# A change to a kernel

A Trainium2 kernel in Tile for eight cores. Each change is traced through the code before it is run; then its result is given, and at the end why.

## The inputs

From the reference program:

~~~python
kernel_name = 'mk_hybrid_d1_jaxref_r8_488964'
~~~

The reference program's inputs, by name, type and shape, before any split over the cores:

~~~text
L0_attn_a_x: bfloat16 [8, 256, 128]
L0_attn_a_Wq: bfloat16 [128, 128]
L0_attn_a_Wk: bfloat16 [128, 128]
L0_attn_a_Wv: bfloat16 [128, 128]
L0_attn_a_Wo: bfloat16 [128, 128]
L0_attn_a_bo: bfloat16 [128]
L0_attn_b_Wqkv: bfloat16 [384, 128]
L0_attn_b_bqkv: bfloat16 [384]
L0_attn_b_Wo: bfloat16 [128, 128]
L0_attn_b_bo: bfloat16 [128]
L0_ffn_router_w: bfloat16 [16, 128]
L0_ffn_bias: bfloat16 [16]
L0_ffn_gate_w: bfloat16 [16, 128, 128]
L0_ffn_up_w: bfloat16 [16, 128, 128]
L0_ffn_down_w: bfloat16 [16, 128, 128]
L0_ffn_sh_gate_w: bfloat16 [128, 256]
L0_ffn_sh_up_w: bfloat16 [128, 256]
L0_ffn_sh_down_w: bfloat16 [256, 128]
~~~

## The kernel

This version passes the check below.

~~~python
import numpy as np
import concourse.bass as bass
import concourse.tile as tile
from concourse import mybir
F32 = mybir.dt.float32
BF = mybir.dt.bfloat16
HF = mybir.dt.float16
ALU = mybir.AluOpType
ACT = mybir.ActivationFunctionType
AX = mybir.AxisListType
ET = mybir.EngineType
EXPS = "natural_log_exp_and_others"
SILUS = "silu_and_others"
ATT_ORDER = (
    "pkm:2 pqm:3 pk:4 k2v pq:6 q2a pv:6 k0v qua q0a q1p p1_10:7|p1_9:2 kua rr10 vba q3p p1_0:3|p1_2:5 "
    "p1_11:4 rr9 cp0 k3p cp2 rr11 k1p p1_8:6|p1_3:7 cp3 rr8 p1_1:3|p1_15:2 cp1 p1_7:5|p1_4:4 rr15 mt20:7 "
    "cp7 ma20w cp4 la0 p1_14:6|p1_5:3 cp5 rr14 p2_8:2|p1_6:5 ex8 p2_10:7|p2_9:4 lb0 ex9 mt31:3 lc0 cp6 "
    "ma31h lr0 p1_12:6|p2_11:2 p2_15:4 ex10 la1 ex11 mt00:3 p2_14:5 ma00w ex15 lb1 ex14 lc1 p2_2:7|p2_1:2 "
    "lr1 ex2 p1_13:3|p2_3:4 rr12 av10 ex1 mt10:5 p2_0:7 ma10w ex3 rr13 ex0 p2_6:6|p2_7:2|p2_4:5 mt30:4 "
    "ex6 p2_5:3 ma30h ex7 av2 ex4 ex5 p2_12:7|p2_13:6 av7 av9 av0 av6 ex12 av1 av4 av5 av15 ex13 av11 av3 "
    "av8 av12 av14 av13 "
).split()
FIRST = int(next(x for x in ATT_ORDER if x[:3] == "p1_").split(":")[0][3:]) // 4
FOLDS = sorted({x[2:4] for x in ATT_ORDER if x[:2] == "ma"})
NPIECE = 4
RS8 = float(1.0 / np.sqrt(8.0))
LAST_DOWN = 8
MOE_ORDER = (
    "pl:1 h5:2 tanh h1:3 silu5 u3:4 s2 h2:5 prA prB h3:6 silu1 red u1:7 mx0 u8:1 mx1 sc sk0 silu3 h6:2 sk1 "
    "h7:3 e0 e1 wv0 uc1 wv1 u2:6 tt3 silu2 ttp1 u6:7 rec silu6 u5:4 c41 c40 u7:5 tt2 uc5 cbt:2 tt6 uc7 ttp5 "
    "u0:6 silu7 g23v h0:4 h4:5 g22v uc8 h8:7 g26v ttp7 u4:3 silu4 g21v d2 d3 silu8 g25v d6 tt4 uc0 d5 ttp8 d1 "
    "g27v silu0 g24v d7 ttv0 d4 g28v d0 d8 "
).split()
def input_shard_spec():
    return {"L0_attn_a_x": (("core_a", "core_b", "hbm"), None, None)}
def _consts():
    import ml_dtypes
    p = np.arange(128)
    ident = np.eye(128, dtype=np.float32)
    causal = (np.arange(64)[None, :] >= (p % 64)[:, None]).astype(np.float32)
    blk = np.zeros((128, 16, 9), np.float32)
    blk[p, p // 8, :] = 1.0
    sel = (np.arange(16)[None, :] == (p % 32)[:, None]).astype(np.float32)
    hm = (((p // 8) % 4)[:, None] == np.arange(4)[None, :]).astype(np.float32)
    er = ((p % 32)[:, None] == (8 * ((np.arange(4) + 1) % 4))[None, :]).astype(np.float32)
    bfc = np.concatenate([ident, causal, blk.reshape(128, 144), sel], axis=1).astype(ml_dtypes.bfloat16)
    fc = np.concatenate([hm, hm / np.sqrt(8.0), er], axis=1).astype(np.float32)
    return bfc, fc
def kernel(tc, ins, outs):
    nc = tc.nc
    out = outs[0]
    V, S, G, T = nc.vector, nc.scalar, nc.gpsimd, nc.tensor
    bfc_np, fc_np = _consts()
    bfc_d = nc.inline_tensor(bfc_np, name="bfc")
    fc_d = nc.inline_tensor(fc_np, name="fcst")
    with tc.sbuf_pool(name="w", bufs=1) as wp, tc.sbuf_pool(name="act", bufs=1) as ap, tc.sbuf_pool(
        name="roll", bufs=4
    ) as rp, tc.psum_pool(name="ps", bufs=1) as pp:
        every = wp.tile([128, 8, 256], BF, name="every")
        res = pp.tile([128, 512], F32, tag="res", name="res")
        def bank(i, name, dt=F32):
            return pp.tile([128, 512 if dt == F32 else 1024], dt, tag=f"b{i}", name=name)
        dma = nc.sync.dma_start
        x0 = wp.tile([128, 2, 128], BF, name="x0")
        dma(x0[:], ins["L0_attn_a_x"][0].rearrange("(p c) d -> p c d", c=2))
        wa = wp.tile([128, 4, 128], BF, name="wa")
        bfc = wp.tile([128, 352], BF, name="bfc_s")
        dma(bfc[:], bfc_d[:])
        for i, k in ((1, "Wk"), (0, "Wq"), (2, "Wv"), (3, "Wo")):
            dma(wa[:, i, :], ins["L0_attn_a_" + k][:, :])
        ident = bfc[:, 0:128]
        causal = bfc[:, 128:192]
        blk = bfc[:, 192:336]
        sel = bfc[:, 336:352]
        fcst = wp.tile([128, 12], F32, name="fcst_s")
        dma(fcst[:], fc_d[:])
        hm = fcst[:, 0:4]
        hms = fcst[:, 4:8]
        er = fcst[:, 8:12]
        bo = wp.tile([1, 2, 128], BF, name="bo_s")
        dma(bo[:, 0, :], ins["L0_attn_a_bo"][:].unsqueeze(0))
        rw = wp.tile([16, 128], BF, name="rw")
        dma(rw[:], ins["L0_ffn_router_w"][:, :])
        rb = wp.tile([128, 16], BF, name="rb")
        dma(rb[:], ins["L0_ffn_bias"][:].unsqueeze(0).to_broadcast([128, 16]))
        gw = wp.tile([128, 18, 128], BF, name="gw")
        uw = wp.tile([128, 18, 128], BF, name="uw")
        dw = wp.tile([128, 18, 128], BF, name="dw")
        for t, k in ((gw, "sh_gate_w"), (uw, "sh_up_w")):
            dma(t[:, 0:2, :].rearrange("p e f -> p (e f)"), ins["L0_ffn_" + k][:, :])
        dma(dw[:, 0:2, :], ins["L0_ffn_sh_down_w"].rearrange("(e d) f -> d e f", e=2))
        wb = wp.tile([128, 4, 128], BF, name="wb")
        def experts(hf):
            sl = slice(2 + 8 * hf, 10 + 8 * hf)
            for t, k in ((gw, "gate_w"), (uw, "up_w")):
                dma(t[:, sl, :], ins["L0_ffn_" + k][8 * hf : 8 * hf + 8].rearrange("e d f -> d e f"))
            dma(
                dw[:, sl, :].rearrange("p (q k) d -> p q k d", q=2),
                ins["L0_ffn_down_w"][8 * hf : 8 * hf + 8].rearrange("e f d -> (e f) d").rearrange("(q p k) d -> p q k d", q=2, k=4),
            )
        dma(wb[:, 0:3, :], ins["L0_attn_b_Wqkv"].rearrange("(t p) i -> p t i", p=128))
        bqr = wp.tile([1, 384], BF, name="bqr")
        dma(
            bqr[:].rearrange("p (c h d) -> p c h d", c=3, h=16),
            ins["L0_attn_b_bqkv"].rearrange("(h c d) -> c h d", h=16, c=3, d=8).unsqueeze(0),
        )
        dma(wb[:, 3, :], ins["L0_attn_b_Wo"][:, :])
        experts(0)
        experts(1)
        dma(bo[:, 1, :], ins["L0_attn_b_bo"][:].unsqueeze(0))
        with tc.manual_schedule(engines={ET.PE, ET.Activation, ET.DVE, ET.Pool}):
            S.preload_act_table_set(EXPS)
            zer = wp.tile([128, 256], HF, name="zer")
            G.memset(zer[:], 0.0)
            eps = wp.tile([128, 1], F32, name="eps")
            G.memset(eps[:], 1e-5)
            one1 = wp.tile([1, 128], BF, name="one1")
            G.memset(one1[:], 1.0)
            va = wp.tile([128, 2, 16, 9], HF, name="va")
            G.memset(va[:], 1.0)
            identh = wp.tile([128, 128], HF, name="identh")
            vb = wp.tile([128, 2, 16, 9], HF, name="vb")
            Mj = {f: wp.tile([128, 2, 128], HF, name="M" + f) for f in FOLDS}
            rt = {}
            junk = {}
            def warm_bank(i):
                junk[0] = bank(i, "junk")
            def warm(n, w=256):
                for _ in range(n):
                    T.matmul(junk[0][:, 0:w], zer[:, 0:128], zer[:, 0:w], start=True, stop=True, skip_group_check=True)
            def late_memsets():
                G.memset(vb[:], 1.0)
                for f in FOLDS:
                    G.memset(Mj[f][:], 0.0)
                for tag in "bd":
                    rt[tag] = dict(
                        gs=ap.tile([128, 2, 8], F32, name="gs" + tag),
                        sm=ap.tile([128, 2, 17], F32, name="smk" + tag),
                        sc=ap.tile([128, 2, 17], F32, name="sc" + tag),
                    )
                    G.memset(rt[tag]["gs"][:], -1e30)
                    G.memset(rt[tag]["sm"][:], 1e30)
                    G.memset(rt[tag]["sc"][:], 2e-20)
            def layernorm(x, tag, banks, jb, natural=False, mid=None, post=None, fill=(0, 0, 0)):
                st = ap.tile([128, 2, 6], F32, name="st" + tag)
                mv = ap.tile([128, 2, 2], F32, name="mv" + tag)
                rs = ap.tile([128, 2], F32, name="rs" + tag)
                xc = ap.tile([128, 2, 128], HF, name="xc" + tag)
                xn = ap.tile([128, 2, 128], HF, name="xn" + tag)
                xT = ap.tile([128, 256], HF, name="xT" + tag)
                warm_bank(jb)
                for c in range(2):
                    V.bn_stats(st[:, c, :], x[c])
                for c in range(2):
                    V.bn_aggr(mv[:, c, :], st[:, c, :])
                S.activation(rs[:], mv[:, :, 1], ACT.Ln, bias=eps[:])
                S.activation(rs[:], rs[:], ACT.Exp, scale=-0.5)
                if post is not None:
                    post()
                for c in range(2):
                    V.tensor_scalar(xc[:, c, :], x[c], mv[:, c, 0:1], None, op0=ALU.subtract)
                if mid is not None:
                    mid()
                warm(fill[0])
                pt = [bank(banks[c], f"xt{c}", HF) for c in range(2)]
                for c in range(2):
                    V.tensor_scalar(xn[:, c, :], xc[:, c, :], rs[:, c : c + 1], None, op0=ALU.mult)
                    T.transpose(pt[c][:, 0:128], xn[:, c, :], identh[:])
                    warm(fill[1 + c])
                for c in range(2):
                    dst = xT[:].rearrange("p (t c) -> p c t", c=2)[:, c, :] if natural else xT[:, c * 128 : c * 128 + 128]
                    V.tensor_copy(dst, pt[c][:, 0:128])
                return xT
            resc = [res[:, 0:128], res[:, 128:256]]
            waT = wp.tile([128, 512], BF, name="waT")
            warm_bank(7)
            warm(8)
            pw = bank(1, "pw", BF)
            def wa_t(i):
                T.transpose(pw[:, i * 128 : i * 128 + 128], wa[:, i, :], ident)
            def a_mid():
                G.tensor_copy(identh[:], ident)
                wa_t(1)
                wa_t(0)
                S.copy(waT[:, 0:256], pw[:, 0:256])
            xT = layernorm([x0[:, 0, :], x0[:, 1, :]], "a", (2, 3), 7, natural=True, mid=a_mid, fill=(2, 0, 1))
            wa_t(2)
            T.matmul(res[:, 0:256], ident, x0[:].rearrange("p c d -> p (c d)"), start=True, stop=False, skip_group_check=True)
            S.copy(waT[:, 256:384], pw[:, 256:384])
            pk, pq, pvv = bank(4, "pk"), bank(5, "pq"), bank(6, "pv")
            T.matmul(pk[:, 0:256], waT[:, 128:256], xT[:], start=True, stop=True)
            T.matmul(pq[:, 0:256], waT[:, 0:128], xT[:], start=True, stop=True)
            for c in range(2):
                T.matmul(pvv[:, c * 128 : c * 128 + 128], xT[:, c * 128 : c * 128 + 128], waT[:, 256:384], start=True, stop=True)
            wa_t(3)
            T.matmul(
                res[:, 0:256].rearrange("p (c d) -> p c d", c=2),
                one1[:],
                bo[:, 0:1, :].to_broadcast([1, 2, 128]),
                start=False,
                stop=False,
                skip_group_check=True,
            )
            warm(4)
            rk = ap.tile([128, 256], HF, name="rk")
            ek = ap.tile([128, 256], HF, name="ek")
            mq = ap.tile([128, 256], HF, name="mq")
            eq = ap.tile([128, 256], HF, name="eq")
            kT = ap.tile([128, 256], HF, name="kTa")
            qT = ap.tile([128, 256], HF, name="qTa")
            ktok = ap.tile([128, 2, 128], HF, name="ktok")
            km = ap.tile([128, 4, 256], HF, name="km")
            S.activation(rk[:], pk[:, 0:256], ACT.Relu, scale=-1.0)
            V.tensor_scalar(mq[:], pq[:, 0:256], 0.0, None, op0=ALU.min)
            S.activation(ek[:], rk[:], ACT.Exp, scale=-1.0)
            S.activation(eq[:], mq[:], ACT.Exp)
            V.scalar_tensor_tensor(kT[:], pk[:, 0:256], 0.0, ek[:], op0=ALU.max, op1=ALU.add)
            V.scalar_tensor_tensor(qT[:], pq[:, 0:256], 0.0, eq[:], op0=ALU.max, op1=ALU.add)
            S.copy(waT[:, 384:512], pw[:, 384:512])
            S.activation(km[:, 3, :], kT[:], ACT.Identity, scale=hm[:, 3:4])
            for j in range(3):
                V.tensor_scalar(km[:, j, :], kT[:], hm[:, j : j + 1], None, op0=ALU.mult)
            pkt = bank(2, "pkt", HF)
            for c in range(2):
                T.transpose(pkt[:, c * 128 : c * 128 + 128], kT[:, c * 128 : c * 128 + 128], identh[:])
            warm(2)
            S.copy(ktok[:].rearrange("p c d -> p (c d)"), pkt[:, 0:256])
            S.copy(va[:, :, :, 0:8], pvv[:, 0:256].rearrange("p (c h d) -> p c h d", c=2, d=8))
            sbt = (3, 4, 5, 1)
            sbanks = [bank(sbt[b], f"sb{b}") for b in range(4)]
            sm = [ap.tile([128, 8, 64], HF, name=f"sm{b}") for b in range(4)]
            def scores(c):
                for j in (0, 1, 3, 2):
                    for par in range(2):
                        t0 = c * 128 + par * 64
                        for b in (3, 0, 2, 1):
                            T.matmul(
                                sbanks[b][64 * par : 64 * par + 64, (c * 4 + j) * 64 : (c * 4 + j) * 64 + 64],
                                km[32 * b : 32 * b + 32, j, t0 : t0 + 64],
                                qT[32 * b : 32 * b + 32, t0 : t0 + 64],
                                start=True,
                                stop=True,
                            )
            scores(0)
            scores(1)
            pst = bank(6, "pst")
            va2 = va[:].rearrange("p c h e -> p c (h e)")
            T.matmul(pst[:, 0:144], ktok[0:64, 0, :], va2[0:64, 0, :], start=True, stop=True)
            T.matmul(pst[:, 144:288], ktok[:, 0, :], va2[:, 0, :], start=True, stop=True)
            T.matmul(pst[:, 288:432], ktok[:, 0, :], va2[:, 0, :], start=True, stop=False)
            T.matmul(pst[:, 288:432], ktok[0:64, 1, :], va2[0:64, 1, :], start=False, stop=True)
            stt = ap.tile([128, 3, 144], HF, name="stt")
            smr = ap.tile([128, 4, 8, 64], HF, name="smr")
            cm4 = causal.unsqueeze(1).to_broadcast([128, 4, 64])
            def sbv(b, c):
                return sbanks[b][:, c * 256 : c * 256 + 256].rearrange("p (j e) -> p j e", j=4)
            def sbcopy(b, c):
                S.copy(smr[:, b, 4 * c : 4 * c + 4, :], sbv(b, c))
            def mask(eng, b, c, raw):
                src = smr[:, b, 4 * c : 4 * c + 4, :] if raw else sbv(b, c)
                eng.tensor_tensor(sm[b][:, 4 * c : 4 * c + 4, :], src, cm4, op=ALU.mult)
            def rows_of(par):
                return slice(64 * par, 64 * par + 64)
            def inter(c, par):
                T.matmul(
                    pav[c][par][rows_of(par), 0:144],
                    qT[:, c * 128 + par * 64 : c * 128 + par * 64 + 64],
                    stt[:, c * 2 + par - 1, :],
                    start=False,
                    stop=True,
                    skip_group_check=True,
                )
            def av_heads(b, c, first):
                for j in range(4):
                    h = 4 * b + j
                    for par in range(2):
                        T.matmul(
                            pav[c][par][rows_of(par), h * 9 : h * 9 + 9],
                            sm[b][rows_of(par), c * 4 + j, :],
                            va[rows_of(par), c, h, :],
                            start=(first and j == 0),
                            stop=True,
                            skip_group_check=True,
                        )
            for c in range(2):
                sbcopy(3, c)
                sbcopy(2, c)
                sbcopy(1, c)
            mask(V, 0, 0, False)
            mask(G, 3, 0, True)
            mask(V, 0, 1, False)
            mask(V, 2, 0, True)
            mask(V, 1, 0, True)
            V.tensor_tensor(
                stt[:],
                pst[:, 0:432].rearrange("p (c e) -> p c e", c=3),
                blk.unsqueeze(1).to_broadcast([128, 3, 144]),
                op=ALU.mult,
            )
            mask(G, 3, 1, True)
            mask(V, 2, 1, True)
            mask(V, 1, 1, True)
            den = ap.tile([128, 2, 16], F32, name="den")
            oa = ap.tile([128, 2, 16, 8], HF, name="oa")
            oT = ap.tile([128, 256], HF, name="oTa")
            pav = []
            pvs = []
            ot = {}
            def den_ops(c):
                for par in range(2):
                    r = rows_of(par)
                    V.tensor_scalar(den[r, c, :], pvs[c][par][r, :, 8], 1e-5, None, op0=ALU.add)
            def oa_ops(c):
                for par in range(2):
                    r = rows_of(par)
                    V.tensor_tensor(
                        oa[r, c], pvs[c][par][r, :, 0:8], den[r, c, :].unsqueeze(2).to_broadcast([64, 16, 8]), op=ALU.mult
                    )
                ot[c] = bank((2, 7)[c], f"ot{c}", HF)
                T.transpose(ot[c][:, 0:128], oa[:, c].rearrange("p h d -> p (h d)"), identh[:])
            for c in range(2):
                pav.append([bank((2, 3)[c], f"pav{c}0"), bank((7, 5)[c], f"pav{c}1")])
                pvs.append([pav[c][par][:, 0:144].rearrange("p (h e) -> p h e", h=16) for par in range(2)])
            for b, c in ((0, 0), (2, 0), (3, 0), (1, 0), (0, 1)):
                av_heads(b, c, b == 0)
            inter(0, 1)
            av_heads(2, 1, False)
            av_heads(3, 1, False)
            inter(1, 0)
            inter(1, 1)
            av_heads(1, 1, False)
            warm_bank(6)
            warm(1)
            den_ops(0)
            V.reciprocal(den[:, 0, :], den[:, 0, :])
            oa_ops(0)
            den_ops(1)
            V.reciprocal(den[:, 1, :], den[:, 1, :])
            V.tensor_copy(oT[:, 0:128], ot[0][:, 0:128])
            wbT = wp.tile([128, 512], BF, name="wbT")
            rwT = wp.tile([128, 16], BF, name="rwT")
            pwb = bank(4, "wtb", BF)
            for i in range(4):
                T.transpose(pwb[:, i * 128 : i * 128 + 128], wb[:, i, :], ident)
            T.transpose(pwb[:, 512:528], rw[:], ident[0:16, 0:16])
            warm(3)
            oa_ops(1)
            V.tensor_copy(oT[:, 128:256], ot[1][:, 0:128])
            S.copy(
                wbT[:, 0:384].rearrange("p (c h d) -> p c h d", c=3, d=8),
                pwb[:, 0:384].rearrange("p (h c d) -> p c h d", c=3, d=8),
            )
            S.copy(wbT[:, 384:512], pwb[:, 384:512])
            S.copy(rwT[:], pwb[:, 512:528])
            late_memsets()
            rb2 = wp.tile([128, 2, 16], F32, name="rb2")
            for c in range(2):
                G.tensor_scalar(rb2[:, c, :], rb[:], 2.0, 3.0, op0=ALU.mult, op1=ALU.add)
            warm(2)
            oTc = oT[:].rearrange("p (t c) -> p c t", c=2)
            for c in range(2):
                T.matmul(resc[c], oTc[:, c, :], waT[:, 384:512], start=False, stop=True, skip_group_check=True)
            wbm = wp.tile([128, 2, 128], BF, name="wbm")
            G.memset(wbm[:], 0.0)
            bqm = wp.tile([1, 2, 128], BF, name="bqm")
            G.memset(bqm[:], 0.0)
            for t, d in ((wbm, wbT[:, 0:256]), (bqm, bqr[:, 0:256])):
                dv = t[:].rearrange("p c (b j e) -> p c b j e", b=4, j=4)[:, :, :, FIRST, :]
                sv = d.rearrange("p (c b j e) -> p c b j e", c=2, b=4, j=4)[:, :, :, FIRST, :]
                G.tensor_copy(dv, sv)
            G.memset(bqm[:].rearrange("p c (b j e) -> p c b j e", b=4, j=4)[:, 1, :, (FIRST + 1) % 4, 0:1], 1.0)
            zc = wp.tile([128, 1], F32, name="zc")
            G.memset(zc[:], 0.0)
            zcol = zc[:]
            def moe(tag, mid, fill):
                R = rt[tag]
                xT = layernorm(resc, "m" + tag, (6, 7), 5, mid=mid, post=lambda: S.preload_act_table_set(SILUS), fill=fill)
                ph, pu, aa, gg, gc, us = {}, {}, {}, {}, {}, {}
                def w_of(w, i, k):
                    if i == 0:
                        return w[:, k, :]
                    lo = 2 + 4 * ((i - 1) // 2)
                    kk = 2 * ((i - 1) % 2) + k
                    return w[:, lo : lo + 4, :].rearrange("p e f -> p (e f)")[:, kk::4]
                def h_mm(i, bk):
                    ph[i] = bank(bk[0], "ph")
                    for k in range(2):
                        T.matmul(ph[i][:, k * 256 : k * 256 + 256], w_of(gw, i, k), xT[:], start=True, stop=True)
                def u_mm(i, bk):
                    pu[i] = bank(bk[0], "pu")
                    for k in range(2):
                        T.matmul(pu[i][:, k * 256 : k * 256 + 256], w_of(uw, i, k), xT[:], start=True, stop=True)
                def silu(i):
                    aa[i] = rp.tile([128, 512], HF, name="a_silu", bufs=9)
                    S.activation(aa[i][:], ph[i][:], ACT.Silu)
                def u_copy(i):
                    us[i] = rp.tile([128, 512], HF, name="u_act", bufs=8)
                    S.copy(us[i][:], pu[i][:])
                def tt(i, eng):
                    gg[i] = rp.tile([128, 512], HF, name="g_act", bufs=9)
                    eng.tensor_tensor(gg[i][:], aa[i][:], (us[i] if i in us else pu[i])[:], op=ALU.mult)
                pcb, cb = {}, {}
                def cb_t(bk):
                    t = bank(bk[0], "pcb", HF)
                    for q in range(4):
                        pcb[q] = t[:, q * 256 : q * 256 + 256]
                        for c in range(2):
                            for j in range(4):
                                T.transpose(
                                    pcb[q][32 * j : 32 * j + 32, c * 128 : c * 128 + 128],
                                    cw[:, c, 4 * q + j : 4 * q + j + 1].to_broadcast([128, 32]),
                                    identh[:],
                                )
                def cb_copy(q):
                    cb[q] = rp.tile([128, 256], HF, name="cb", bufs=4)
                    S.copy(cb[q][:], pcb[q])
                def g2(i, eng):
                    gc[i] = rp.tile([128, 512], HF, name="g2", bufs=8)
                    q = (i - 1) // 2
                    src = cb[q][:] if eng is G else pcb[q]
                    eng.tensor_tensor(
                        gc[i][:].rearrange("p (k t) -> p k t", k=2),
                        gg[i][:].rearrange("p (k t) -> p k t", k=2),
                        src.unsqueeze(1).to_broadcast([128, 2, 256]),
                        op=ALU.mult,
                    )
                def down(i):
                    g = gg[i] if i == 0 else gc[i]
                    for k in range(2):
                        for c in range(2):
                            T.matmul(
                                resc[c],
                                g[:, k * 256 + c * 128 : k * 256 + c * 128 + 128],
                                dw[:, 2 * i + k, :],
                                start=False,
                                stop=(i == LAST_DOWN and k == 1),
                                skip_group_check=True,
                            )
                gs, smk, sc = R["gs"], R["sm"], R["sc"]
                th = ap.tile([128, 2, 16], F32, name="th" + tag)
                s2 = ap.tile([128, 8, 2, 4], F32, name="s2" + tag)
                prs = ap.tile([128, 8, 6], F32, name="prs" + tag)
                m8 = ap.tile([128, 2, 8], F32, name="m8" + tag)
                e8 = ap.tile([128, 2, 8], F32, name="e8" + tag)
                wv = ap.tile([128, 2, 17], F32, name="wv" + tag)
                ws = ap.tile([128, 2], F32, name="ws" + tag)
                cw = ap.tile([128, 2, 16], HF, name="cw" + tag)
                def routing(step):
                    if step == "s2":
                        V.tensor_tensor(
                            s2[:],
                            th[:].rearrange("p c (g a) -> p (c g) a", a=4).unsqueeze(2).to_broadcast([128, 8, 2, 4]),
                            rb2[:].rearrange("p c (g a) -> p (c g) a", a=4).unsqueeze(2).to_broadcast([128, 8, 2, 4]),
                            op=ALU.add,
                        )
                    elif step in ("prA", "prB"):
                        s2f = s2[:].rearrange("p g r a -> p g (r a)")
                        lo, w, sh = (0, 4, 1) if step == "prA" else (4, 2, 2)
                        V.tensor_tensor(prs[:, :, lo : lo + w], s2f[:, :, 0:w], s2f[:, :, sh : sh + w], op=ALU.add)
                    elif step == "red":
                        V.tensor_reduce(gs[:, :, 0:4], prs[:].rearrange("p (c g) s -> p c g s", c=2), axis=AX.X, op=ALU.max)
                    elif step == "rec":
                        V.reciprocal(ws[:], ws[:])
                    else:
                        c = int(step[-1])
                        step = step[:-1]
                        if step == "mx":
                            V.max(m8[:, c, :], gs[:, c, :])
                        elif step == "sk":
                            V.scalar_tensor_tensor(
                                smk[:, c, 0:16].rearrange("p (g a) -> p g a", a=4),
                                gs[:, c, 0:4].unsqueeze(2).to_broadcast([128, 4, 4]),
                                m8[:, c, 1:2],
                                s2[:, 4 * c : 4 * c + 4, 0, :],
                                op0=ALU.is_ge,
                                op1=ALU.mult,
                            )
                        elif step == "e":
                            V.max(e8[:, c, :], smk[:, c, 0:16])
                        elif step == "wv":
                            V.scalar_tensor_tensor(
                                wv[:, c, :],
                                smk[:, c, :],
                                e8[:, c, 3:4],
                                sc[:, c, :],
                                op0=ALU.is_ge,
                                op1=ALU.mult,
                                accum_out=ws[:, c : c + 1],
                            )
                        else:
                            V.tensor_scalar(
                                cw[:, c, :],
                                wv[:, c, 0:16],
                                ws[:, c : c + 1],
                                2.5,
                                op0=ALU.mult,
                                op1=ALU.mult,
                            )
                for item in MOE_ORDER:
                    name, _, bk = item.partition(":")
                    bk = [int(x) for x in bk.split(",")] if bk else []
                    if name == "pl":
                        pl = bank(bk[0], "pl")
                        for c in range(2):
                            T.matmul(pl[:, c * 16 : c * 16 + 16], xT[:, c * 128 : c * 128 + 128], rwT[:], start=True, stop=True)
                    elif name == "tanh":
                        S.activation(th[:], pl[:, 0:32].rearrange("p (c e) -> p c e", c=2), ACT.Tanh, scale=0.5)
                    elif name == "sc":
                        S.activation(sc[:, :, 0:16], th[:], ACT.Identity, bias=1.0)
                    elif name.startswith("cbt"):
                        cb_t(bk)
                    elif name.startswith("cb"):
                        cb_copy(int(name[2:]))
                    elif name.startswith("silu"):
                        silu(int(name[4:]))
                    elif name.startswith("tt"):
                        tt(int(name[-1]), G if name[2] == "p" else V)
                    elif name.startswith("uc"):
                        u_copy(int(name[2:]))
                    elif name.startswith("g2"):
                        g2(int(name[2]), G if name[3] == "p" else V)
                    elif name[0] == "h":
                        h_mm(int(name[1:]), bk)
                    elif name[0] == "u":
                        u_mm(int(name[1:]), bk)
                    elif name[0] == "d":
                        down(int(name[1:]))
                    else:
                        routing(name)
                if tag == "b":
                    S.preload_act_table_set(EXPS)
            moe("b", None, (7, 0, 1))
            pb, pr = {}, {}
            def bias_mm(name, bk):
                i = 0 if name[1] == "q" else 1
                lhs = bqm[:, i, :] if name[2:] else bqr[:, 128 * i : 128 * i + 128]
                pb[name] = bank(int(bk), name)
                T.matmul(
                    pb[name][:, 0:256], lhs, one1[:, 0:1].to_broadcast([1, 256]), start=True, stop=False, skip_group_check=True
                )
                if name == "pq":
                    T.matmul(
                        pb["pq"][:, 256:512].rearrange("p (c d) -> p c d", c=2),
                        one1[:],
                        bqr[:, 256:384].unsqueeze(1).to_broadcast([1, 2, 128]),
                        start=False,
                        stop=False,
                        skip_group_check=True,
                    )
            for item in ATT_ORDER[:6]:
                name, _, bk = item.partition(":")
                if name in ("pq", "pk", "pqm", "pkm"):
                    bias_mm(name, bk)
            xT = layernorm(resc, "c", (5, 7), 1, fill=(8, 0, 1))
            kj = ap.tile([128, 4, 256], HF, name="kj")
            qj = ap.tile([128, 4, 256], HF, name="qj")
            q2 = ap.tile([128, 4, 256], HF, name="q2")
            pav = bank(1, "pavb")
            tree = {
                j: [ap.tile([128, nb, 2, w], HF, name=f"tr{j}_{w}") for w in ((256, 128, 64, 32) if nb == 4 else (256, 128, 64))]
                for j, nb in ((j, sum(f"cp{4 * j + b}" in ATT_ORDER for b in range(4))) for j in range(4))
                if nb
            }
            ku = ap.tile([128, 256], HF, name="ku")
            qu = ap.tile([128, 256], HF, name="qu")
            def evac_whole(kind, act):
                dst, src = (qu if kind == "q" else ku)[:], pb["p" + kind][:, 0:256]
                if kind == "k":
                    (S.copy if act else V.tensor_copy)(dst, src)
                elif act:
                    S.activation(dst, src, ACT.Copy, scale=RS8)
                else:
                    V.tensor_scalar(dst, src, RS8, None, op0=ALU.mult)
            def evac_masked(kind, j, eng):
                src, dst, add = (qu, qj, zcol) if kind == "q" else (ku, kj, er[:, j : j + 1])
                if kind == "q" and eng is V:
                    V.tensor_scalar(dst[:, j, :], src[:], hm[:, j : j + 1], None, op0=ALU.mult)
                else:
                    eng.tensor_scalar(dst[:, j, :], src[:], hm[:, j : j + 1], add, op0=ALU.mult, op1=ALU.add)
            def evac(kind, j, act):
                dst = (qj if kind == "q" else kj)[:, j, :]
                if j == FIRST:
                    src = pb[f"p{kind}m"][:, 0:256]
                    if kind == "q" and act:
                        S.activation(dst, src, ACT.Copy, scale=RS8)
                    elif kind == "q":
                        V.tensor_scalar(dst, src, RS8, None, op0=ALU.mult)
                    else:
                        (S.copy if act else V.tensor_copy)(dst, src)
                elif kind == "q":
                    if act:
                        S.activation(dst, pb["pq"][:, 0:256], ACT.Copy, scale=hms[:, j : j + 1])
                    else:
                        V.tensor_scalar(dst, pb["pq"][:, 0:256], hms[:, j : j + 1], None, op0=ALU.mult)
                elif act:
                    S.activation(dst, pb["pk"][:, 0:256], ACT.Identity, bias=er[:, j : j + 1], scale=hm[:, j : j + 1])
                else:
                    V.tensor_scalar(dst, pb["pk"][:, 0:256], hm[:, j : j + 1], er[:, j : j + 1], op0=ALU.mult, op1=ALU.add)
            def score(kind, n, half):
                j, b = n // 4, n % 4
                rows = slice(32 * b, 32 * b + 32)
                t = pb[kind + str(n)]
                cols = slice(half * 256, half * 256 + 256)
                blk_ = slice(half * 128, half * 128 + 128)
                if kind == "p1_":
                    T.matmul(t[:, cols], qj[rows, j, blk_], kj[rows, j, :], start=True, stop=True)
                else:
                    T.matmul(t[:, cols], kj[rows, j, blk_], q2[rows, j, :], start=True, stop=True)
            def neg_max(n):
                j, b = n // 4, n % 4
                col = 32 * b + 8 * ((j + 1) % 4)
                src = pb["p1_" + str(n)][:].rearrange("p (c k) -> p c k", c=2)
                f = f"{j}{b // 2}" if f"{j}1" in FOLDS else f"{j}0"
                V.tensor_reduce(Mj[f][:, :, col], src, axis=AX.X, op=ALU.max, negate=True)
            def av_b(n):
                j, b = n // 4, n % 4
                h = 4 * b + j
                for c in range(2):
                    for kt in range(2):
                        T.matmul(
                            pav[:, c * 144 + h * 9 : c * 144 + h * 9 + 9],
                            pr[n][:, kt, c * 128 : c * 128 + 128],
                            vb[:, kt, h, :],
                            start=(kt == 0),
                            stop=(kt == 1),
                            skip_group_check=True,
                        )
            def split(tok):
                m = 3 if tok[:3] in ("p1_", "p2_") else 2
                return tok[:m], tok[m:]
            for item in ATT_ORDER:
                toks = [x.partition(":") for x in item.split("|")]
                for tok, _, bk in toks:
                    if bk and tok not in ("pq", "pk", "pqm", "pkm", "pv"):
                        pb[tok] = bank(int(bk), tok, HF if tok[:2] == "mt" else F32)
                name = toks[0][0]
                head, arg = split(name)
                if name in ("pq", "pk", "pqm", "pkm"):
                    i = 0 if name[1] == "q" else 1
                    lhs = wbm[:, i, :] if name[2:] else wbT[:, 128 * i : 128 * i + 128]
                    if name not in pb:
                        bias_mm(name, toks[0][2])
                    T.matmul(pb[name][:, 0:256], lhs, xT[:], start=False, stop=True, skip_group_check=True)
                elif name == "pv":
                    pvb = pb["pq"][:, 256:512]
                    for c in range(2):
                        cs = slice(c * 128, c * 128 + 128)
                        T.matmul(pvb[:, cs], xT[:, cs], wbT[:, 256:384], start=False, stop=True, skip_group_check=True)
                    T.matmul(
                        res[:, 0:256].rearrange("p (c d) -> p c d", c=2),
                        one1[:],
                        bo[:, 1:2, :].to_broadcast([1, 2, 128]),
                        start=False,
                        stop=False,
                        skip_group_check=True,
                    )
                elif name[:2] == "vb":
                    vsrc = pb["pq"][:, 256:512].rearrange("p (c h d) -> p c h d", c=2, d=8)
                    (S.copy if name[2] == "a" else V.tensor_copy)(vb[:, :, :, 0:8], vsrc)
                elif name[0] in "kq" and name[1].isdigit():
                    if name[2] in "sp":
                        evac_masked(name[0], int(name[1]), V if name[2] == "s" else G)
                    else:
                        evac(name[0], int(name[1]), name[2] == "a")
                elif name[:2] in ("ku", "qu"):
                    evac_whole(name[0], name[2] == "a")
                elif head in ("p1_", "p2_"):
                    for half in range(2):
                        for tok, _, _ in toks:
                            hd, n = split(tok)
                            score(hd, int(n), half)
                elif head == "cp":
                    n = int(arg)
                    S.copy(tree[n // 4][0][:, n % 4], pb["p1_" + arg][:].rearrange("p (c k) -> p c k", c=2))
                elif head in ("la", "lb", "lc"):
                    a, o = tree[int(arg)]["abc".index(head[1]) :][:2]
                    w = o.shape[3]
                    V.tensor_tensor(o[:], a[:, :, :, 0:w], a[:, :, :, w : 2 * w], op=ALU.max)
                elif head == "lr":
                    j = int(arg)
                    nb = tree[j][0].shape[1]
                    off = 8 * ((j + 1) % 4)
                    dst = Mj[f"{j}0"][:, :, off : 32 * (nb - 1) + off + 1 : 32].rearrange("p c b -> p b c")
                    V.tensor_reduce(dst, tree[j][-1][:], axis=AX.X, op=ALU.max, negate=True)
                elif head == "rr":
                    neg_max(int(arg))
                elif head == "mt":
                    for c in range(2):
                        T.transpose(pb[name][:, c * 128 : c * 128 + 128], Mj[arg][:, c, :], identh[:])
                elif head == "ma":
                    j = int(arg[0])
                    r = slice(0, 128) if arg[2] == "w" else slice(64 * int(arg[1]), 64 * int(arg[1]) + 64)
                    V.tensor_tensor(q2[r, j, :], qj[r, j, :], pb["mt" + arg[:2]][r, 0:256], op=ALU.add)
                elif head == "ex":
                    n = int(arg)
                    pr[n] = rp.tile([128, 2, 256], HF, name="pr", bufs=16)
                    S.activation(pr[n][:], pb["p2_" + arg][:].rearrange("p (k q) -> p k q", k=2), ACT.Exp)
                elif head == "av":
                    av_b(int(arg))
            warm_bank(5)
            warm(3)
            rden = ap.tile([128, 2, 4, 4], F32, name="rden")
            ob = ap.tile([128, 2, 4, 4, 8], HF, name="ob")
            pv = pav[:, 0:288].rearrange("p (c b j e) -> p c b j e", c=2, b=4, j=4)
            for c in range(2):
                V.reciprocal(rden[:, c], pv[:, c, :, :, 8])
            for c in range(2):
                V.tensor_tensor(
                    ob[:, c],
                    pv[:, c, :, :, 0:8],
                    rden[:, c].unsqueeze(3).to_broadcast([128, 4, 4, 8]),
                    op=ALU.mult,
                )
            oT = ap.tile([128, 256], HF, name="oTb")
            ot = [bank(6 + c, f"otb{c}", HF) for c in range(2)]
            for c in range(2):
                T.transpose(ot[c][:, 0:128], ob[:, c].rearrange("p b j d -> p (b j d)"), identh[:])
            warm(1)
            for c in range(2):
                V.tensor_copy(oT[:, c * 128 : c * 128 + 128], ot[c][:, 0:128])
                T.matmul(resc[c], oT[:, c * 128 : c * 128 + 128], wbT[:, 384:512], start=False, stop=True, skip_group_check=True)
            moe("d", None, (8, 0, 1))
            mine = ap.tile([128, 2, 128], BF, name="mine")
            S.copy(mine[:].rearrange("p c d -> p (c d)"), res[:, 0:256])
        mf = mine[:].rearrange("p c d -> p (c d)")
        parts = [slice(i * 128 // NPIECE, (i + 1) * 128 // NPIECE) for i in range(NPIECE)]
        with tc.collective(replica_groups=[list(range(8))], shared_outs=[every[:]], sems=NPIECE) as cc:
            incs = []
            for r, sem in zip(parts, cc.sems):
                incs.append(cc.remote_dma_broadcast_einops(every[r], mf[r], remote_sem=sem, repeat="R p f -> S p R f"))
            for r, sem, inc in zip(parts, cc.sems, incs):
                cc.wait_inc(sem, inc, acquire=[every[r]])
        for r in parts:
            dma(out.rearrange("r (p c) d -> p r (c d)", c=2)[r], every[r])
~~~

## The check

Each version is built for the chip and then run in the instruction-level simulator with its race detector on. The run must end, and the outputs must be finite and agree with the reference within bounds. A version can fail by a data race, a semaphore race, a deadlock, NaN or inf, wrong values, a read of memory that it has not written, or a refusal by the build. The simulator fills memory that was never written with NaN and refuses most reads of bytes that still belong to an earlier tile. Tile gives a tile its slot at its first write; tiles of one tag take their slots in the order in which the code first writes them, while other ready work may be reordered; a deadlock over slots is found when the kernel is built.

## Change 1, to the kernel above

~~~diff
--- before.py
+++ after.py
@@ -12,13 +12,13 @@
 EXPS = "natural_log_exp_and_others"
 SILUS = "silu_and_others"
 ATT_ORDER = (
-    "pkm:2 pqm:3 pk:4 k2v pq:6 q2a pv:6 k0v qua q0a q1p p1_10:7|p1_9:2 kua rr10 vba q3p p1_0:3|p1_2:5 "
-    "p1_11:4 rr9 cp0 k3p cp2 rr11 k1p p1_8:6|p1_3:7 cp3 rr8 p1_1:3|p1_15:2 cp1 p1_7:5|p1_4:4 rr15 mt20:7 "
-    "cp7 ma20w cp4 la0 p1_14:6|p1_5:3 cp5 rr14 p2_8:2|p1_6:5 ex8 p2_10:7|p2_9:4 lb0 ex9 mt31:3 lc0 cp6 "
-    "ma31h lr0 p1_12:6|p2_11:2 p2_15:4 ex10 la1 ex11 mt00:3 p2_14:5 ma00w ex15 lb1 ex14 lc1 p2_2:7|p2_1:2 "
-    "lr1 ex2 p1_13:3|p2_3:4 rr12 av10 ex1 mt10:5 p2_0:7 ma10w ex3 rr13 ex0 p2_6:6|p2_7:2|p2_4:5 mt30:4 "
-    "ex6 p2_5:3 ma30h ex7 av2 ex4 ex5 p2_12:7|p2_13:6 av7 av9 av0 av6 ex12 av1 av4 av5 av15 ex13 av11 av3 "
-    "av8 av12 av14 av13 "
+    "pqm:2 pkm:3 pk:4 q2v pq:7 k2a k0v qua p1_9:6 q1a q3p q0s pv:7 rr9 kua vba p1_11:2|p1_2:3|p1_8:5 k1p "
+    "p1_0:4 rr11 cp2 p1_10:7 k3p p1_3:6 cp0 rr8 p1_4:3 p1_1:2 cp3 p1_15:4 rr10 p1_5:5 cp1 p1_14:6 rr15 "
+    "cp4 mt20:7 p1_7:2 ma20w cp5 rr14 cp7 p2_9:3|p2_10:4|p2_8:7 la0 ex8 mt31:5 ma31h ex9 lb0 "
+    "p1_6:6|p2_11:2 cp6 lc0 p2_15:7|p2_14:5 lr0 ex11 la1 ex14 mt00:3 av11 ma00w ex15 lb1 ex10 lc1 "
+    "p2_3:6|p2_2:2|p1_13:5|p1_12:3 p2_1:7 lr1 ex3 rr12 ex2 mt10:4 p2_0:6 ma10w ex1 rr13 ex0 "
+    "p2_5:3|p2_6:2|p2_7:4 mt30:7 ex5 av8 ma30h p2_4:5 ex6 ex7 p2_12:6|p2_13:3 av5 ex4 av15 av3 av9 av2 "
+    "av7 ex12 av14 av10 av6 av1 ex13 av4 av12 av0 av13 "
 ).split()
 FIRST = int(next(x for x in ATT_ORDER if x[:3] == "p1_").split(":")[0][3:]) // 4
 FOLDS = sorted({x[2:4] for x in ATT_ORDER if x[:2] == "ma"})
~~~

### Trace

1. The single hunk replaces the text of `ATT_ORDER`; no other line changes.
   - Diff line 1: the prelude becomes `pqm:2 pkm:3 pk:4 q2v pq:7 k2a`. Tile `pq` moves from tag `b6` to `b7`; `pqm` and `pkm` swap `b2` and `b3`. `p1_9:6` now stands alone, `q1` and `q0` come as `q1a` and `q0s`, and `p1_11:2|p1_2:3|p1_8:5` is a group of three.
   - Diff lines 2 and 3: new order and banks for the other `p1_` products, `cp`, `rr`, `mt20`, `mt31`, and p2_8 to p2_11.
   - Diff lines 4 to 7: new order and banks for `mt00`, `mt10`, `mt30`, the remaining `p2_`, and the `ex` and `av` items, with a group of four.
   - Derived values touched: `FIRST`, `FOLDS`, the slice `ATT_ORDER[:6]`, and the `tree` sizes.

2. Derived values. The first item starting with `p1_` is `p1_9:6`; its `split(":")[0][3:]` is "9", and 9 // 4 = 2, so `FIRST` is 2 as before. The `ma` items are `ma20w`, `ma31h`, `ma00w`, `ma10w` and `ma30h`, giving `FOLDS` = 00, 10, 20, 30, 31, the same set. `cp0` to `cp7` all occur, so `tree` has j = 0 and 1 with nb = 4. Closed.

3. Prelude slice. `for item in ATT_ORDER[:6]:` covers indices 0 to 5: `pqm:2`, `pkm:3`, `pk:4`, `q2v`, `pq:7`, `k2a`. All four bias names remain inside it. `bias_mm("pq", "7")` runs `pb[name] = bank(int(bk), name)`, a tile of tag `b7`, and at once writes it: `T.matmul(pb[name][:, 0:256], lhs, ... start=True, stop=False ...)`, then columns 256:512 with the value bias. The first write, and with it the slot request, therefore precedes the next statement.

4. The next statement is `xT = layernorm(resc, "c", (5, 7), 1, fill=(8, 0, 1))`. Inside it, `pt = [bank(banks[c], f"xt{c}", HF) for c in range(2)]` makes `xt0` on tag `b5` and `xt1` on tag `b7`. Junk is on `b1`. The pool is `tc.psum_pool(name="ps", bufs=1)`, so tag `b7` has one slot. Question: is `pq` finished with that slot before `xt1` is first written by `T.transpose(pt[c][:, 0:128], xn[:, c, :], identh[:])` at c = 1?

5. Accesses to `pq` after the prelude:
   - Item 4, `pq:7`: `name not in pb` is false, so the same tile is kept, and `T.matmul(pb[name][:, 0:256], lhs, xT[:], start=False, stop=True, ...)` accumulates into it.
   - `qua` and `q1a` read columns 0:256.
   - `pv` accumulates `T.matmul(pvb[:, cs], xT[:, cs], wbT[:, 256:384], ...)` into columns 256:512.
   - `vba` reads columns 256:512.
   All of these are traced after the layernorm, and the two accumulating ones take `xT` as an operand.

6. Where `xT` comes from: `V.tensor_copy(dst, pt[c][:, 0:128])` for c = 0 and 1, where c = 1 reads `xt1`. The cycle is then:
   - `xt1`'s first write needs the only `b7` slot;
   - that slot is held by `pq` until its last accessor, `vba`;
   - `vba` needs the `pv` matmuls, which need `xT`;
   - the c = 1 half of `xT` needs the copy from `xt1`.
   The engine order closes it too. Under `tc.manual_schedule` with PE among the engines, the `xt1` transpose stands before the `pq` and `pv` matmuls, and the Trainium skill (TensorE: Matmul & The Clock Gate) says that MATMULs start and complete in program order, only weight loads being pulled ahead.

7. Could some path break the cycle? A dtype difference does not: `bank` uses the tag `f"b{i}"` for both F32 and HF. A second buffer does not exist. A rewrite of `pb["pq"]` under another bank does not occur: the loop that creates tiles excludes `pq` and `pv` by name, so the 7 on `pv:7` is never used either. Tiles of one tag are first written in code order, so `xt1` cannot go ahead of `pq`. Before the change `pq:6` held `b6`, while the layernorm used 5, 7 and 1, so no tag was shared. The suspicion is followed to failure: a slot deadlock.

8. Could `pqm`, `pkm` or `pk` do the same? They sit on `b2`, `b3` and `b4`. The layernorm touches only 5, 7 and 1. No.

9. Remaining operands. `q3p` and `q0s` call `evac_masked`, which reads `qu`, written by the earlier `qua`. `k1p` and `k3p` read `ku`, written by `kua` ahead of both. On GpSimd the operands `qu`, `ku`, `hm`, `er`, `zcol` are all SBUF, so the rule in the Trainium skill (PSUM — Partial Sum Buffer) that GpSimd cannot touch PSUM is met. `p1_4` follows `q1a` and `k1p`; `p1_15` follows `q3p` and `k3p`. Closed.

10. Remaining banks, first third. `p1_11:2` follows `q2v`, the reader of `pqm`; `p1_2:3` follows `k2a`; `p1_8:5` replaces `xt0`. `p1_0:4` follows `kua`, and `p1_10:7` follows `vba`. `p1_3:6` follows `rr9`. `p1_4:3` follows `cp2`, `p1_1:2` follows `rr11`, `p1_15:4` follows `cp0`, `p1_5:5` follows `rr8`, `p1_14:6` follows `cp3`. Closed.

11. Middle. `mt20:7` follows `rr10`, and rr8 to rr11 all precede it. `p1_7:2` follows `cp1`. `p2_9:3`, `p2_10:4`, `p2_8:7` follow `cp4`, `rr15`, `ma20w`. `mt31:5` follows `cp5`, `rr14` and `rr15`. `p1_6:6` follows `rr14`; `p2_11:2` follows `cp7`; `p2_15:7` follows `ex8`, and `p2_14:5` follows `ma31h`. Closed.

12. Last part. The group of four uses 6, 2, 5, 3 after `cp6`, `ex11`, `ex14`, `ma00w`. `mt10:4` follows `ex10` and `lr1`. `p2_5:3`, `p2_6:2`, `p2_7:4`, `mt30:7` follow `rr12`, `ex2`, `ma10w`, `ex1`; `p2_4:5`, `p2_12:6`, `p2_13:3` follow `rr13`, `ex0`, `ex5`. Every `av` follows its `ex`, and all sixteen heads appear. These hand-overs hold no second cycle.

13. Weighing. One fault is found, and it does not depend on timing: `pq` now shares the single-slot tag `b7` with `xt1` of layernorm "c", while `pq`'s release depends on the output of that layernorm. No race or wrong value can be reached before it. The forecast is a deadlock over a PSUM slot, met when the kernel is built.

Verdict before the run: it deadlocks (chance of passing: 3 in 100).

### Result

The version deadlocked.

~~~text
concourse.bass_interp.DeadlockException: Deadlock detected!
Tile xt1_757 (needed by I-761, InstMatmult from kernel.py::168) is waiting for a slot of tag 'b7' of pool 'ps' (bufs=1); all of that tag's slots are held by pq_730.
If the tiles on a line above must be live at the same time, raise bufs= for their tag or give some of them another tag.
Core 0, ins I-762, InstMatmult from kernel.py::130 deadlocked waiting for instruction I-761, InstMatmult from kernel.py::168 to start in instruction I-762
Core 0, ins I-764, InstTensorCopy from kernel.py::172 deadlocked waiting for instruction I-761, InstMatmult from kernel.py::168 to complete in instruction I-764
Core 0, ins I-779, InstMatmult from kernel.py::643 deadlocked waiting for instruction I-764, InstTensorCopy from kernel.py::172 to complete in instruction I-779
Core 0, ins I-779, InstMatmult from kernel.py::643 deadlocked waiting for instruction I-762, InstMatmult from kernel.py::130 to start in instruction I-779
Core 0, ins I-780, InstMatmult from kernel.py::643 deadlocked waiting for instruction I-764, InstTensorCopy from kernel.py::172 to complete in instruction I-780
Core 0, ins I-780, InstMatmult from kernel.py::643 deadlocked waiting for instruction I-779, InstMatmult from kernel.py::643 to start in instruction I-780
Core 0, ins I-781, InstMatmult from kernel.py::643 deadlocked waiting for instruction I-780, InstMatmult from kernel.py::643 to start in instruction I-781
Core 0, ins I-782, InstTensorScalarPtr from kernel.py::587 deadlocked waiting for instruction I-779, InstMatmult from kernel.py::643 to complete in instruction I-782
Core 0, ins I-782, InstTensorScalarPtr from kernel.py::587 deadlocked waiting for instruction I-764, InstTensorCopy from
~~~

## Trying a fix

Steps 4 to 7 found this fault: `xt1_757`, needed by I-761, waits for `b7`, held by `pq_730`. `xt1` needs a bank free of prelude tiles. Tag `b6` is free; returning `pq` there would block `p1_9:6`, which precedes `vba`.

~~~diff
--- before.py
+++ after.py
@@ -552,5 +552,5 @@
                 if name in ("pq", "pk", "pqm", "pkm"):
                     bias_mm(name, bk)
-            xT = layernorm(resc, "c", (5, 7), 1, fill=(8, 0, 1))
+            xT = layernorm(resc, "c", (5, 6), 1, fill=(8, 0, 1))
             kj = ap.tile([128, 4, 256], HF, name="kj")
             qj = ap.tile([128, 4, 256], HF, name="qj")
~~~

The prelude holds b2, b3, b4 and b7, while layernorm "c" takes b5, b6 and b1, so the cycle is gone. The last earlier `b6` tile is `u0:6`, read by `ttv0` before the prelude. `p1_9:6` comes after the copy out of `xt1`. The new risk is a later hand-over that the deadlock hid; walking every tag through the order shows each reader ahead of the next tile, and no bank is added. Chance of passing: 94 in 100.

The patched version passed the check.

The run confirms that `xt1` on `b6` cures the slot cycle for the check, and that no later hand-over fails there; the patched version was not run on a chip. One detail of the forecast is false: "read by `ttv0`". `uc0` reads that bank, and `ttv0` takes its copy `us[0]`. The whole order is kept, and no dependency beyond the needed ones is added. Exchanging banks 6 and 7 throughout `ATT_ORDER` is another place to mend.

## Why change 1 failed

The deciding rule is that one slot serves a tag and is held until its tile's last access; it comes from the code's `bufs=1` and the message. Before the change the same layernorm lines were protected by `pq:6`, since they used only `b5`, `b7` and `b1`.

On a chip. The build stops while the instructions are being ordered, so no program exists and nothing reaches a chip.

The trace in hindsight. Steps 3 to 6 decided it.

Step 1 is false in some details. It lists under "Diff lines 2 and 3" the items "p2_8 to p2_11", but `p2_11:2` stands on the fourth new line, in `p1_6:6|p2_11:2`; the third holds `p2_9`, `p2_10` and `p2_8`. The same entry claims the other `p1_` products, `cp` and `rr` for the second and third lines, but `p1_6` and `cp6` stand on the fourth new line, `p1_13`, `p1_12`, `rr12` and `rr13` on the fifth, and `rr9` on the first; `ex8` and `ex9`, which it places on lines 4 to 7, stand on the third. Nothing later depends on these.

The result settles step 7: neither dtype nor ordering gave `xt1` another slot. The hand-overs of steps 10 to 12 were not run in the failing version. The patched version keeps every item and bank of `ATT_ORDER` as the change wrote them, and it passed, so the check found no second fault in them. Its one difference is that `b6` takes the place of `b7` for `xt1`: `p1_9:6` now follows `xt1` on `b6`, and on `b7` `p1_10:7` now follows `pq` directly.

To carry over. When a reordered schedule string assigns a PSUM bank to a tile that is first written before a helper call, compare that bank with every bank the helper uses, and check whether the tile's last use depends on the helper's output.
